# A change to a kernel

A Trainium2 kernel in raw Bass. Each change is traced through the code before it is run; then its result is given, and at the end why.

## The inputs

The reference program's inputs, by name, type and shape:

~~~text
x: float32 [8, 256, 256]
ctx_2048: float32 [8, 64, 256]
mask_Bx1xSxS2_ff0: float32 [8, 1, 256, 64]
mask_BxS2_ik0: int32 [8, 64]
L0_xattn_Wq: float32 [256, 256]
L0_xattn_bq: float32 [256]
L0_xattn_Wk: float32 [256, 64]
L0_xattn_bk: float32 [64]
L0_xattn_Wv: float32 [256, 64]
L0_xattn_bv: float32 [64]
L0_xattn_Wo: float32 [256, 256]
L0_xattn_bo: float32 [256]
L0_xattn_gamma: float32 [256]
L0_xattn_beta: float32 [256]
L1_xattn_q_w: float32 [256, 256]
L1_xattn_q_b: float32 [256]
L1_xattn_kv_w: float32 [256, 512]
L1_xattn_kv_b: float32 [512]
L1_xattn_out_w: float32 [256, 256]
L1_xattn_out_b: float32 [256]
L1_xattn_postnorm_w: float32 [256]
L1_xattn_mlp_w1: float32 [256, 1024]
L1_xattn_mlp_b1: float32 [1024]
L1_xattn_mlp_w2: float32 [1024, 256]
L1_xattn_mlp_b2: float32 [256]
L2_xattn_w_q: float32 [256, 256]
L2_xattn_w_k: float32 [256, 256]
L2_xattn_w_v: float32 [256, 256]
L2_xattn_w_o: float32 [256, 256]
L2_xattn_alpha: float32 []
L3_xattn_ln1_scale: float32 [256]
L3_xattn_ln1_offset: float32 [256]
L3_xattn_wq1: float32 [256, 2048]
L3_xattn_bq1: float32 [2048]
L3_xattn_wk1: float32 [256, 2048]
L3_xattn_bk1: float32 [2048]
L3_xattn_wv1: float32 [256, 2048]
L3_xattn_bv1: float32 [2048]
L3_xattn_wo1: float32 [2048, 256]
L3_xattn_bo1: float32 [256]
L3_xattn_bias_k1: float32 [1, 1, 16, 128]
L3_xattn_bias_v1: float32 [1, 1, 16, 128]
L3_xattn_ln2_scale: float32 [256]
L3_xattn_ln2_offset: float32 [256]
L3_xattn_wq2: float32 [256, 2048]
L3_xattn_bq2: float32 [2048]
L3_xattn_wk2: float32 [256, 2048]
L3_xattn_bk2: float32 [2048]
L3_xattn_wv2: float32 [256, 2048]
L3_xattn_bv2: float32 [2048]
L3_xattn_wo2: float32 [2048, 256]
L3_xattn_bo2: float32 [256]
L3_xattn_bias_k2: float32 [1, 1, 16, 128]
L3_xattn_bias_v2: float32 [1, 1, 16, 128]
L3_xattn_ln_mlp_scale: float32 [256]
L3_xattn_ln_mlp_offset: float32 [256]
L3_xattn_w_fc1: float32 [256, 1024]
L3_xattn_b_fc1: float32 [1024]
L3_xattn_w_fc2: float32 [1024, 256]
L3_xattn_b_fc2: float32 [256]
~~~

## The kernel

This version passes the check below. Parts that the changes do not touch are left out, as marked.

~~~python
from contextlib import ExitStack
import numpy as np
import concourse.bass as bass
from concourse import mybir
F32 = mybir.dt.float32
I32 = mybir.dt.int32
F32R = mybir.dt.float32r
BF16 = mybir.dt.bfloat16
ALU = mybir.AluOpType
ACT = mybir.ActivationFunctionType
X = mybir.AxisListType.X
PARTS = ((0, 0), (0, 1), (1, 0))
# ... lines 13 to 18 left out
P = 128
D = 256
KT = D // P
B = 8
S = 256
# ... lines 24 to 29 left out
H0, G0, D0 = 32, 8, 8
# ... lines 31 to 42 left out
QC = CH // P
# ... lines 44 to 66 left out
        self.sem, self.steps, self.per, self.k = sem(name), list(steps), len(steps), 0
# ... lines 68 to 80 left out
        self.sem, self.per, self.seed = sem(name), per, per + 1
# ... lines 82 to 88 left out
        self.sem, self.per, self.seed = earlier.sem, per, earlier.end(iterations)
# ... lines 90 to 94 left out
def build(nc, io, out):
    ctx = ExitStack()
    with ctx:
        def sem(name):
            return ctx.enter_context(nc.semaphore(name))
        def sb(name, shape, dt=F32, where=ctx):
            return where.enter_context(nc.sbuf_tensor(name, shape, dt))
        ps = ctx.enter_context(nc.psum_tensor("ps", [P, 8, 512], F32))
# ... lines 103 to 132 left out
        l0 = ExitStack()
        w0 = sb("w0", [P, 1664], where=l0)
        kbd = sb("kbd", [P, KT, B, 4 * SC], where=l0)
        vbd = sb("vbd", [P, B * G0, 2, 2 * D0], where=l0)
        maski = sb("maski", [P, B * SC], I32, where=l0)
        mask0 = sb("mask0", [P, NQ, SC], where=l0)
        ones = sb("ones", [P, P], where=l0)
        qp0 = [sb(f"qp0_{n}", [P, KT, S], F32R, where=l0) for n in ("high", "low")]
        kp0 = [sb(f"kp0_{n}", [P, KT, 4 * SC], F32R, where=l0) for n in ("high", "low")]
        p0 = [sb(f"p0_{u}", [P, 1024], where=l0) for u in range(4)]
        mx0 = [sb(f"mx0_{u}", [P, H0 // 2], where=l0) for u in range(4)]
        pT0 = [sb(f"pT0_{t}", [P, 8, P], where=l0) for t in range(2)]
        oT0 = [sb(f"oT0_{t}", [P, 2 * P], where=l0) for t in range(2)]
        ri0 = sb("ri0", [P, H0], where=l0)
# ... lines 147 to 153 stand in the diff
        xg0 = sb("xg0", [P, D], where=l0)
        l0.close()
        l1 = ExitStack()
        stack = lambda name, t, keys: sb(f"{name}1_{t}", [STACK_ROWS, H1, keys], BF16, where=l1)
        qs1, ks1 = ([stack(name, t, keys) for t in (1, 2)] for name, keys in (("qs", S), ("ks", KEYS1)))
        pT1 = [[sb(f"pT1_{t}_{r}", [P, 2 * S], where=l1) for r in range(PIECES)] for t in range(2)]
        vt1 = [sb(f"vt1_{t}", [P, 3, H1, 2 * D1], where=l1) for t in range(2)]
        oT1 = sb("oT1", [P, QUADS, S], where=l1)
        ao1 = sb("ao1", [P, QT_B, D], where=l1)
        aoT1 = sb("aoT1", [P, KT, S], where=l1)
        xb1 = sb("xb1", [P, QT_B, D], where=l1)
# ... lines 165 to 171 stand in the diff
        pt1 = {n: [sb(f"{n}p1_{t}", [P, 3, KT, S], BF16, where=l1) for t in range(2)] for n in "qk"}
        oz1 = sb("oz1", [3 * H1, KEYS1], BF16, where=l1)
        l1p = ExitStack()
        tc1 = sb("tc1", [P, KT, C], where=l1p)
        pc1 = sb("pc1", [P, 3, KT, C], BF16, where=l1p)
        l1p.close()
        mp1 = sb("mp1", [QT_B * H1, 2, P], BF16, where=l1)
        y1 = sb("y1", [P, QT_B, D], where=l1)
        n1 = sb("n1", [P, QT_B, D], where=l1)
        l1.close()
        attn01.close()
        mlp1 = ExitStack()
        def mlp_tiles(m, raw_a, raw_b, where):
            part = lambda name, shape: [sb(f"{name}{m}_{c}", shape, F32R, where=where) for c in ("high", "low")]
# ... lines 186 to 223 left out
        cp3 = [sb(f"cp3_{n}", [P, KT, C], F32R, where=prep) for n in ("high", "low")]
        wh3 = [sb(f"wh3_{t}", [P, SPLIT], F32R, where=prep) for t in range(2)]
        wl3 = [sb(f"wl3_{t}", [P, SPLIT], F32R, where=prep) for t in range(2)]
        kh = [sb(f"kh_{n}", [P, C], F32R, where=prep) for n in ("high", "low")]
        vh = [sb(f"vh_{n}", [P, C], F32R, where=prep) for n in ("high", "low")]
# ... lines 229 to 245 left out
        dma_x, dma_xT0, dma_xT, dma_c, dma_rowv, dma_w0, dma_w1, dma_w2, dma_m, dma_k, dma_m1, dma_m3 = [
            sem(f"loaded_{n}") for n in ("x", "xT_first", "xT", "ctx", "row_vectors", "w0", "w1", "w2", "masks", "consts", "mlp1", "mlp3")]
        dma_bun = [sem(f"loaded_heads_{t}") for t in range(BUNS)]
        dma_out = sem("stored_out")
        ppe = Steps(sem, "prep_pe", ["k0", "v0", "v1"])
        pdv = Steps(sem, "prep_dve", ["ones", "k0", "v0", "m1", "v1"])
        ppo = Steps(sem, "prep_pool", ["zeros"])
        def tallies(stage, owned, **per):
            return {k: Tally(sem, f"{stage}_{k}", n, owned) for k, n in per.items()}
        def counting_on(stage, **names):
# ... lines 256 to 262 stand in the diff
        E1 = tallies("l1_pe", own_pe, k_ctx=1, q=1, k=1, v=1, scores=UNITS, max_turned=1, pieces=QUADS * PIECES, heads=QUADS,
                     heads_back=2, heads_turned=1, projected=1, normed_turned=1)
        A1 = tallies("l1_act", own_act, q=1, k=1, q_high=1, k_high=1, v=1, max_high=1, weights=QUADS * PIECES, heads=QUADS,
                     heads_turned=1, normed_turned=1, k_ctx=1, k_ctx_high=1)
        D1t = tallies("l1_dve", own_dve, maxima=UNITS, max_low=1, inverse=2, heads=2, sums=1, squares=2,
                      mean=1, normed=1)
        G1 = tallies("l1_pool", own_pool, k_ctx_rest=1, k_ctx_mid=1, k_ctx_low=1, rows=2, values_zero=2, values_ones=2, q_rest=1, k_rest=1, q_mid=1, k_mid=1, q_low=1, k_low=1, values=1,
                     mask=1, bias=1, root=1)
        dma_part = [sem(f"stored_parts_{t}") for t in range(2)]
        dma_part_ctx = sem("stored_parts_ctx")
        dma_stack = [sem(f"loaded_stacks_{t}") for t in range(3)]
# ... lines 274 to 278 left out
        AM = [mlp_counts(A1, B, gelu=("weights", FT), h_high=("heads", FT), xc=("heads_turned", QC), wa_high=("q_high", 4))]
        DM = [mlp_counts(D1t, B, h_low=("maxima", FT), wa_low=("inverse", 4), wb_high=("squares", 4), x_high=("sums", 1),
                         stats=("heads", QC), mean=("mean", QC), eps=("normed", QC), normed=("max_low", QC))]
        DM[0].update(mlp_counts(G1, B, first=("k_ctx_rest", QC), rows=("k_ctx_mid", QC)))
        GM = [mlp_counts(G1, B, x_low=("q_low", 1), wb_low=("k_low", 4), root=("root", QC), xb=("bias", QC))]
        for of, steps in ((EM, dict(up=FT, down=QC, turned=QC)), (AM, dict(gelu=FT, h_high=FT, xc=QC, wa_high=4)),
                          (DM, dict(h_low=FT, wa_low=4, wb_high=4, x_high=1, stats=QC, mean=QC, eps=QC, normed=QC, first=QC, rows=QC)),
                          (GM, dict(x_low=1, wb_low=4, root=QC, xb=QC))):
            turns = lambda k: 1 if k in ("wa_high", "wa_low", "wb_high", "wb_low") else NCH
            of.append({k: LaterTally(of[0][k], turns(k) if k not in ("turned", "xc", "stats", "mean", "eps", "normed", "root") else 0, per)
                       for k, per in steps.items()})
        E2 = mlp_counts(E1, B, keys=("q", 1), keys_q=("k", 1), values=("v", 1), values_out=("max_turned", 2), turned=("pieces", 1),
                        scores=("heads_turned", 1), weights_turned=("projected", 1), out=("normed_turned", 1))
        A2 = mlp_counts(A1, B, keys=("q", 1), keys_q=("k", 1), values=("k_high", 1), values_out=("v", 2), turned=("max_high", 1),
                        weights=("normed_turned", 1), weights_turned=("k_ctx_high", 1))
# ... lines 294 to 300 left out
        AH["ctx_high"] = Tally(sem, "heads_act_ctx_high", 1, own_act)
# ... lines 302 to 304 left out
        E3 = tallies("attn_pe", own_pe, normed=2, scores=2, turned_a=2, turned_b=2, out=2)
# ... lines 306 to 329 left out
        def steps0(order):
            for turn in range(-3, B + 3):
                for word in order.split():
                    step, per = word[0], 4 if word[0] in PER_UNIT else 2 if word[0] in PER_TILE else 1
                    n = int(word[1:]) + per * turn
                    if 0 <= n < per * B:
                        yield step, n // per, n % per
# ... lines 337 to 384 left out
            def wait(t, i, k=0):
                sp.wait_ge(t.sem, t.at(i, k))
                settle(sp)
# ... lines 388 to 465 left out
        def _(pe):
# ... lines 467 to 487 left out
            def wait(t, i, k=0):
                pe.wait_ge(t.sem, t.at(i, k))
# ... lines 490 to 496 left out
            def queries0(i):
# ... lines 498 to 501 left out
                last.then_inc(E0["q"].sem, 1)
            def scores0(i, u):
                t, hf = u // 2, u % 2
                if u == 0:
                    wait(D0t["q_low"], i)
                    wait(G0s["k_low"], i)
                wait(D0t["masked"], i, u - 2)
# ... lines 509 to 513 left out
                last.then_inc(E0["scores"].sem, 1)
            def turn0(i, u):
                wait(A0["weights"], i, u)
                wait(A0["high"], i, u - 1)
                for half, name in ((0, "a"), (1, "b")):
                    if half:
                        wait(A0["heads_out"], i, u - 1)
# ... lines 521 to 523 left out
                    last.then_inc(E0[f"turned_{name}"].sem, 1)
            def values0(i, u):
                wait(A0["high"], i, u)
                for c in range(2):
                    for j in range(4):
                        blk = 8 * (u % 2) + 4 * c + j
                        g = 4 * ((blk // 2) % 2) + blk // 4
                        last = mm(ps[32 * j:32 * j + 32, 5, c * P:(c + 1) * P],
                                  vbd[:, i * G0 + g, :, :].rearrange("p h d -> p (h d)"), pT0[u % 2][:, 4 * c + j, :], start=True, stop=True)
                last.then_inc(E0["values"].sem, 1)
            def heads0(i, k):
                wait(A0["heads_out"], i, k)
                if k % 2 == 0:
                    wait(D0t["heads"], i, k // 2 - 1)
                for c in range(2):
# ... lines 539 to 545 stand in the diff
                    last = tr(ps[:, 7, kt * P:(kt + 1) * P], xn0[c][:, kt * P:(kt + 1) * P], ident)
                last.then_inc(E0["normed_turned"].sem, 1)
            def heads_turned0(i, c):
                wait(D0t["heads"], i, c)
                wait(A0["normed_turned"], i, c - 1)
                if i == c == 0:
                    wait(D0t["q_low"], 1)
                for kt in range(KT):
                    last = tr(ps[:, 7, kt * P:(kt + 1) * P], ao0[:, kt * P:(kt + 1) * P], ident)
                last.then_inc(E0["heads_turned"].sem, 1)
            def projected0(i, c):
                wait(A0["heads_turned"], i, c)
                for kt in range(KT):
                    last = mm(ps[:, 7, 0:D], aoT0[:, kt, :], wt(w0, W0, "wo")[:, kt, :], start=kt == 0, stop=kt == KT - 1)
                last.then_inc(E0["projected"].sem, 1)
# ... lines 561 to 568 left out
            def early1(i):
                wait(D0t["masked"], B - 1, 2 + i)
# ... lines 571 to 583 left out
            for step, i, k in steps0("T1 N-2 S4 V1 H-1 S5 P-1 B0 B1 T2 S6 V2 N-1 T3 H0 S7 V3 P0 T4 Q2 B2 V4 B3"):
                if step == "Q":
                    if i == 1:
                        wait(D0t["q_low"], 0)
                        pe.wait_ge(dma_xT, 16)
                    elif i:
                        wait(D0t["sums"], i - 2, 0)
# ... lines 591 to 626 left out
            def piece1(i, p):
# ... lines 628 to 632 left out
                wait(A1["weights"], i, p - 3)
# ... lines 634 to 644 left out
            def values1(i, g):
                pT = pT1[(QUADS * i + g) % 2]
                wait(A1["heads"], i, g - 1)
                wait(A1["weights"], i, g * PIECES + 4)
# ... lines 649 to 667 left out
            def projected1(i):
                wait(A1["heads_turned"], i)
# ... lines 670 to 679 left out
            for n in SLOTS:
                for move, i, k in slot(n):
# ... lines 682 to 693 left out
                    elif move == "K":
# ... lines 695 to 697 left out
                        if in_range(n - 2):
                            wait(D1t["sums"], n - 2)
# ... lines 700 to 709 left out
                    elif move == "B0":
                        if in_range(n + 3):
                            wait(A1["k"], n + 3)
                        elif in_range(n - 2):
                            wait(D1t["sums"], n - 2)
                        heads_back1(i, 0)
                    elif move == "B1":
                        if in_range(n - 2):
                            wait(A1["normed_turned"], n - 2)
# ... lines 719 to 756 left out
            def move2(move, k):
                if move == "K" or move == "V":
# ... lines 759 to 766 left out
                    last.then_inc(E2["keys" if move == "K" else "values"].sem, 1)
                elif move == "Q":
# ... lines 769 to 773 left out
                    last.then_inc(E2["keys_q"].sem, 1)
                elif move == "W":
# ... lines 776 to 781 left out
                    last.then_inc(E2["values_out"].sem, 1)
                elif move == "X":
# ... lines 784 to 789 left out
                    last.then_inc(E2["turned"].sem, 1)
                elif move == "S":
                    wait(A2["turned"], k)
                    wait(A2["weights"], k - 1)
# ... lines 794 to 796 left out
                    last.then_inc(E2["scores"].sem, 1)
                elif move == "T":
                    wait(A2["weights"], k)
                    wait(A2["weights_turned"], k - 1)
                    wait(AM[0]["gelu"], min(k // QC + 1, NCH - 1), FT - 1)
                    tr(ps[0:SC, 0, 0:P], p2[k % 2][:, :], ident).then_inc(E2["weights_turned"].sem, 1)
                elif move == "O":
                    wait(A2["weights_turned"], k)
                    wait(D2["rows"], k - 1)
                    mm(ps[:, 1, 0:D], pT2[k % 2][:, :], v2[:, k // QT_B, :], start=True, stop=True).then_inc(E2["out"].sem, 1)
            def mlp_down(m, w, i, first):
# ... lines 808 to 810 left out
                for f in range(FT):
# ... lines 812 to 819 left out
                    for t in tiles:
                        high, low = (h[:, f, t * P:(t + 1) * P] for h in w["h"])
# ... lines 822 to 836 left out
            pe.wait_ge(A1["normed_turned"].sem, A1["normed_turned"].end(B))
            pe.wait_ge(D1t["normed"].sem, D1t["normed"].end(B))
# ... lines 839 to 874 left out
            def bias_row(a):
                wait(DH["bias_sum"], (a + 1) * H3 - 1)
                mm(ps[:, 7, 0:D], const("minus_half").broadcast_to([P, P]), vs3[:, :], start=True, stop=True).then_inc(EH["rest"].sem, 1)
            def first_normed(a, k):
# ... lines 879 to 881 left out
                last.then_inc(E3["normed"].sem, 1)
# ... lines 883 to 900 left out
            def attend(a):
                def wait(t, i, k):
                    pe.wait_ge(t.sem, t.at(i, k + a * B * t.per))
                def turn_normed(i, k, first=False):
# ... lines 905 to 915 left out
                    last.then_inc(E3["normed"].sem, 1)
                def scores(i, k):
# ... lines 918 to 924 left out
                    last.then_inc(E3["scores"].sem, 1)
                def turn(i, k):
                    t = k % 2
                    wait(G3["weights"], i, k)
                    p = pn3[t][:, :, :].rearrange("p h k -> p (h k)")
                    for half, name in ((0, "a"), (1, "b")):
# ... lines 931 to 934 left out
                        last.then_inc(E3[f"turned_{name}"].sem, 1)
                def rows_out(i, k, half):
# ... lines 937 to 943 left out
                    if half:
                        last.then_inc(E3["out"].sem, 1)
# ... lines 946 to 982 left out
        def _(act):
            def copy(o, x, bias=0.0, scale=1.0):
                return nc.scalar.activation(o, x, ACT.Identity, bias=bias, scale=scale)
# ... lines 986 to 989 left out
            def wait(t, i, k=0):
                act.wait_ge(t.sem, t.at(i, k))
# ... lines 992 to 994 left out
            def keys_ctx1():
                act.wait_ge(dma_xT, 16)
                wait(E1["k_ctx"], 0)
                for mt in range(KT):
                    last = copy(tc1[:, mt, :], ps[:, 4 + mt, :], bias=pvec("L1_bk", mt))
                last.then_inc(A1["k_ctx"].sem, 1)
                wait(A1["k_ctx"], 0)
                copy(pc1[:, 0, :, :], tc1[:, :, :]).then_inc(A1["k_ctx_high"].sem, 1)
            def queries0(i):
                wait(E0["q"], i)
                wait(E0["scores"], i, -1)
                for mt in range(KT):
                    last = copy(qp0[0][:, mt, :], ps[:, 7, mt * S:(mt + 1) * S], bias=pvec("L0_bq", mt))
                last.then_inc(A0["q_high"].sem, 1)
            def own1(i, kind, bank):
# ... lines 1010 to 1012 left out
                for mt in range(KT):
                    last = copy(t1[kind][:, mt, :], ps[:, bank, mt * S:(mt + 1) * S], bias=pvec(f"L1_b{kind}", mt))
# ... lines 1015 to 1018 left out
                copy(pt1[kind][i % 2][:, 0, :, :], t1[kind][:, :, :]).then_inc(A1[f"{kind}_high"].sem, 1)
            def weights0(i, u):
                wait(G0s["shifted"], i, u)
                exp(p0[u][:, :], p0[u][:, :]).then_inc(A0["weights"].sem, 1)
            def turned0(i, u):
                wait(E0["values"], i, u - 2)
                for half, name in ((0, "a"), (1, "b")):
                    wait(E0[f"turned_{name}"], i, u)
                    last = copy(pT0[u % 2][:, 4 * half:4 * half + 4, :], ps[:, 4 + half, :].rearrange("p (k n) -> p k n", k=4))
                last.then_inc(A0["high"].sem, 1)
            def heads_out0(i, u):
# ... lines 1030 to 1035 stand in the diff
                    last = copy(xT[:, kt, bass.ds(i * S + c * P, P)], ps[:, 7, kt * P:(kt + 1) * P],
                                pvec("L0_beta", kt), pvec("L0_gamma", kt))
                last.then_inc(A0["normed_turned"].sem, 1)
            def heads_columns0(i, c):
                wait(E0["heads_turned"], i, c)
                wait(E0["projected"], i, c - 1)
# ... lines 1042 to 1048 stand in the diff
                        keys_ctx1()
                elif step == "C":
                    turned0(i, k)
                elif step == "E":
                    weights0(i, k)
                elif step == "O":
                    heads_out0(i, k)
                    if i == B - 1 and k == 1:
                        own1(0, "q", 0)
# ... lines 1058 to 1063 stand in the diff
                        own1(1, "q", 2)
                        own1(1, "k", 3)
            def weights1(i, p):
                g, r = p // PIECES, p % PIECES
                quad = QUADS * i + g
                wait(E1["pieces"], i, p)
                if quad >= 2:
                    wait(E1["heads"], i, g - 2)
                exp(pT1[quad % 2][r][:, :], ps[:, 2 + (QUADS * PIECES * i + p) % 3, :], scale=SCALE1).then_inc(A1["weights"].sem, 1)
            def heads1(i, g):
                wait(E1["heads"], i, g)
                if i and g == 0:
                    wait(E1["heads_back"], i - 1, 1)
                copy(oT1[:, g, :], ps[:, 5, 0:S]).then_inc(A1["heads"].sem, 1)
            def columns1(step, i, bank, o, **scaled):
                wait(E1[step], i)
                for kt in range(KT):
                    last = copy(o(kt), ps[:, bank, kt * S:(kt + 1) * S], **{name: pvec(v, kt) for name, v in scaled.items()})
                last.then_inc(A1[step].sem, 1)
            def values1(i):
# ... lines 1084 to 1088 left out
                copy(vt1[i % 2][:, 0:2, :, 0:D1], ps[:, 7, :].rearrange("p (t h d) -> p t h d", t=QT_B, h=H1)
                     ).then_inc(A1["v"].sem, 1)
            def maxima_high1(i):
# ... lines 1092 to 1094 left out
                copy(mp1[:, 0, :], ps[0:QT_B * H1, 7, 0:P]).then_inc(A1["max_high"].sem, 1)
# ... lines 1096 to 1125 left out
            def move2(move, k):
                if move in "kv":
                    step = "keys" if move == "k" else "values"
                    wait(E2[step], 0)
# ... lines 1130 to 1132 left out
                elif move == "q":
                    wait(E2["keys_q"], 0)
# ... lines 1135 to 1137 left out
                elif move == "w":
                    wait(E2["values_out"], 0, k)
                    copy(v2[:, 4 * k:4 * k + 4, :].rearrange("p b n -> p (b n)"), ps[0:SC, 6:8, :].rearrange("p k n -> p (k n)"),
                         scale=alpha[0:SC, :]).then_inc(A2["values_out"].sem, 1)
                elif move == "x":
                    wait(E2["turned"], k)
                    wait(E2["scores"], k - 2)
                    copy(x2T[k % 2][:, :, :], ps[:, 6, 0:D].rearrange("p (k n) -> p k n", k=KT)
                         ).then_inc(A2["turned"].sem, 1)
                elif move == "e":
                    wait(D2["shift"], k)
                    wait(E2["weights_turned"], k - 2)
                    wait(D2["sum"], k - 2)
                    exp(p2[k % 2][:, :], ps[:, 7, 0:SC], bias=sm2[k % 2][:, 0:1], scale=SCALE2
                        ).then_inc(A2["weights"].sem, 1)
                elif move == "c":
                    wait(E2["weights_turned"], k)
                    wait(E2["out"], k - 2)
                    copy(pT2[k % 2][:, :], ps[0:SC, 0, 0:P]).then_inc(A2["weights_turned"].sem, 1)
            def mlp_weights(m, w, n):
                cols = slice(n * F // 4, (n + 1) * F // 4)
                copy(w["wa"][0][:, :, cols], w["raw_a"][:, :, cols]).then_inc(AM[m]["wa_high"].sem, 1)
            def mlp_gelu(m, w, loaded, func):
# ... lines 1161 to 1164 left out
                for i in range(NCH):
                    for f in range(FT):
# ... lines 1167 to 1172 left out
                        copy(w["h"][0][:, f, :], w["hf"][f % 2][:, :]).then_inc(AM[m]["h_high"].sem, 1)
# ... lines 1174 to 1178 left out
            act.wait_ge(E1["normed_turned"].sem, E1["normed_turned"].end(B))
            act.wait_ge(D1t["normed"].sem, D1t["normed"].end(B))
# ... lines 1181 to 1184 left out
            def rounded(m, part):
# ... lines 1186 to 1190 left out
                copy(wh3[m % 2][:, cols], bun[m % BUNS][:, cols]).then_inc(AH["rounded"].sem, 1)
            def own_high(m, name, bank, column, o):
                wait(EH[name], m)
                wait(DH["differences"], m)
                copy(o[:, :], ps[:, bank, :], bias=db3[m % 2][:, column:column + 1]).then_inc(AH["own_high"].sem, 1)
# ... lines 1196 to 1206 left out
            def first_normed(a, k):
                wait(E3["normed"], a * B, k)
                copy(hT[k][:, :, :], ps[:, 4 * k, 0:D].rearrange("p (k n) -> p k n", k=KT)).then_inc(A3["normed"].sem, 1)
            def heads_of(a):
                first, end = a * H3, (a + 1) * H3
                copy(cp3[0][:, :, :], cT[:, :, :]).then_inc(AH["ctx_high"].sem, 1)
# ... lines 1213 to 1232 left out
            def attend(a):
                def wait(t, i, k):
                    act.wait_ge(t.sem, t.at(i, k + a * B * t.per))
                def normed(i, k):
                    wait(E3["normed"], i, k)
                    wait(E3["scores"], i, k - 2)
                    copy(hT[k % 2][:, :, :], ps[:, 6, 0:D].rearrange("p (k n) -> p k n", k=KT)).then_inc(A3["normed"].sem, 1)
                def weights(i, k):
                    wait(D3t["shifted"], i, k)
                    exp(p3[k % 2][:, :, :], p3[k % 2][:, :, :], scale=SCALE3).then_inc(A3["weights"].sem, 1)
                def copied(i, k):
                    wait(E3["out"], i, k - 1)
                    for half, name in ((0, "a"), (1, "b")):
                        wait(E3[f"turned_{name}"], i, k)
                        copy(pT3[half][:, :, :], ps[:, 4 + half, :].rearrange("p (k n) -> p k n", k=4)
                             ).then_inc(A3[f"copied_{name}"].sem, 1)
                def batch(i, left=NQ):
                    for k in range(2):
# ... lines 1251 to 1258 left out
                        for move, n in feed(a, i, k):
                            if move == "A":
                                act.wait_ge(dma_m3, 32)
                                act.wait_ge(E3["scores"].sem, E3["scores"].at(B + 3, 1))
# ... lines 1263 to 1270 left out
            for a in range(2):
# ... lines 1272 to 1276 left out
                else:
                    act.wait_ge(E3["out"].sem, attn_end(E3["out"], 0))
# ... lines 1279 to 1285 left out
        def _(dve):
# ... lines 1287 to 1310 left out
            def mask_row0():
                v.tensor_scalar(mask1[:, :], maski[:, :], 0.0, MASKED, ALU.is_equal, ALU.mult).then_inc(pdv.sem, pdv.did("m1"))
            def values_ctx1():
                dve.wait_ge(ppe.sem, ppe.now(0, "v1"))
                for e in range(2):
                    heads = vc1[:, :, :, :].rearrange("p b (g e r) d -> p (b g) e r d", e=2, r=2)[:, :, e]
                    v.tensor_scalar(heads[:, :, :, D1:D1 + 1],
                                    const("half", e).unsqueeze(2).unsqueeze(3).broadcast_to([P, B * H1 // 4, 2, 1]),
                                    1.0, None, ALU.mult)
                    last = v.tensor_scalar(heads[:, :, :, 0:D1],
                                           ps[:, 0:4, :].rearrange("p k (g e r d) -> p (k g) e r d", e=2, r=2, d=D1)[:, :, e],
                                           const("half", e), None, ALU.mult)
                last.then_inc(pdv.sem, pdv.did("v1"))
            def wait(t, i, k=0):
                dve.wait_ge(t.sem, t.at(i, k))
            def own(t, i, k, ins):
                ins.then_inc(t.sem, 1)
                dve.wait_ge(t.sem, t.at(i, k))
            def queries0(i):
                wait(A0["q_high"], i)
                for mt in range(KT):
                    last = v.scalar_tensor_tensor(qp0[1][:, mt, :], ps[:, 7, mt * S:(mt + 1) * S], pvec("L0_bq", mt),
                                                  qp0[0][:, mt, :].bitcast(F32), ALU.add, ALU.subtract)
                last.then_inc(D0t["q_low"].sem, 1)
            def maxima0(i, u):
                t, hf = u // 2, u % 2
                wait(E0["scores"], i, u)
                wait(E0["turned_b"], i, u - 4)
                p = p0[u][:, :].rearrange("p (h k) -> p h k", k=SC)
                own(D0t["masked"], i, u, v.tensor_tensor(
                    p, ps[:, 2 * hf:2 * hf + 2, :].rearrange("p j (h k) -> p (j h) k", k=SC),
                    mask0[:, bass.ds(2 * i + t, 1), :].broadcast_to([P, H0 // 2, SC]), ALU.add))
                v.tensor_reduce(mx0[u][:, :], p, X, ALU.max).then_inc(D0t["maxima"].sem, 1)
# ... lines 1344 to 1360 stand in the diff
                own(D0t["inverse"], i, c, v.reciprocal(ri0[:, :].unsqueeze(2), av[:, :, D0:D0 + 1]))
                wait(E0["heads_turned"], i, c - 1)
                for kt in range(KT):
                    last = v.tensor_tensor(
                        ao0[:, kt * P:(kt + 1) * P].rearrange("p (j h d) -> p j h d", j=4, h=4),
                        av[:, :, 0:D0].rearrange("p (j k h) d -> p j k h d", j=4, k=2)[:, :, kt],
                        ri0[:, :].rearrange("p (j k h) -> p j k h", j=4, k=2)[:, :, kt].unsqueeze(3).broadcast_to([P, 4, 4, D0]),
                        ALU.mult)
                last.then_inc(D0t["heads"].sem, 1)
            for step, i, k in steps0("N-2 Q1 H-1 M4 Y-1 H0 N-1 M5 M6 Y0 M7"):
# ... lines 1371 to 1379 left out
                elif step == "H":
# ... lines 1381 to 1383 left out
                elif step == "N":
                    normed0(i, k)
# ... lines 1386 to 1392 left out
            def heads_out1(i, t):
# ... lines 1394 to 1396 left out
                if i:
                    wait(E1["heads_turned"], i - 1)
                v.tensor_tensor(ao1[:, t, :].rearrange("p (h d) -> p h d", h=H1), av[:, :, 0:D1],
                                ri1[:, t, :].unsqueeze(2).broadcast_to([P, H1, D1]), ALU.mult).then_inc(D1t["heads"].sem, 1)
            def residual1(i):
                wait(E1["projected"], i)
                wait(G1["bias"], i)
                own(D1t["sums"], i, 0, v.tensor_tensor(y1[:, :, :], ps[:, 6, :].rearrange("p (t n) -> p t n", t=QT_B), xb1[:, :, :],
                                                       ALU.add))
# ... lines 1406 to 1408 left out
                v.tensor_scalar(ms1[:, 1, :], ms1[:, 0, :], 1.0 / D, EPS1, ALU.mult, ALU.add).then_inc(D1t["mean"].sem, 1)
            def normed1(i):
                wait(G1["root"], i)
                if i:
                    wait(E1["normed_turned"], i - 1)
                for t in range(QT_B):
                    last = v.tensor_scalar(n1[:, t, :], y1[:, t, :], ms1[:, 2, t:t + 1], None, ALU.mult)
                last.then_inc(D1t["normed"].sem, 1)
            def maxima_low1(i):
                wait(A1["max_high"], i)
                v.tensor_tensor(mp1[:, 1, :], ps[0:QT_B * H1, 7, 0:P], mp1[:, 0, :], ALU.subtract).then_inc(D1t["max_low"].sem, 1)
# ... lines 1420 to 1436 left out
            def mlp_normed(i, t):
# ... lines 1438 to 1442 left out
                v.tensor_scalar(mv[:, 2:3], mv[:, 1:2], EPS3, None, ALU.add).then_inc(DM[1]["eps"].sem, 1)
# ... lines 1444 to 1446 left out
                                ).then_inc(DM[1]["normed"].sem, 1)
# ... lines 1448 to 1453 left out
            def move2(move, k):
                sm = sm2[k % 2]
                if move == "m":
                    wait(E2["scores"], k)
                    wait(A2["weights"], k - 2)
                    wait(D2["rows"], k - 2)
                    own(D2["maxima"], k, 0, v.tensor_reduce(sm[:, 3:4], ps[:, 7, 0:SC], X, ALU.max, negate=True))
                    v.tensor_scalar(sm[:, 0:1], sm[:, 3:4], SCALE2, None, ALU.mult).then_inc(D2["shift"].sem, 1)
                elif move == "s":
                    wait(A2["weights"], k)
                    own(D2["sum"], k, 0, v.tensor_reduce(sm[:, 1:2], p2[k % 2][:, :], X, ALU.add))
                    v.reciprocal(sm[:, 2:3], sm[:, 1:2]).then_inc(D2["inverse"].sem, 1)
                elif move == "y":
                    wait(E2["out"], k)
                    wait(D2["inverse"], k)
                    v.scalar_tensor_tensor(xr[:, k, :], ps[:, 1, 0:D], sm[:, 2:3], xr[:, k, :], ALU.mult, ALU.add).then_inc(D2["rows"].sem, 1)
# ... lines 1470 to 1477 left out
            def mlp_rows(m, w, loaded):
# ... lines 1479 to 1485 left out
                for i in range(NCH):
# ... lines 1487 to 1494 left out
                    for t in range(QC):
# ... lines 1496 to 1502 left out
                        v.tensor_tensor(rows, ps[:, 2 + t, D:2 * D], rows, ALU.add).then_inc(DM[m]["rows"].sem, 1)
# ... lines 1504 to 1507 left out
            def own_low(m, name, k, bank, parts):
                wait(AH["own_high"], m, k)
                v.scalar_tensor_tensor(parts[1][:, :], ps[:, bank, :], db3[m % 2][:, k:k + 1], parts[0][:, :].bitcast(F32),
                                       ALU.add, ALU.subtract).then_inc(DH[name].sem, 1)
            def head_columns(m):
# ... lines 1513 to 1519 left out
                v.tensor_tensor_reduce(uv3[:, :], w[:, WQ + 1:WQ + 1 + LN_ROW], so3[:, LN_ROW:2 * LN_ROW], 1.0, 0.0,
                                       ALU.mult, ALU.add, w[:, WQ:WQ + 1]).then_inc(DH["offset"].sem, 1)
# ... lines 1522 to 1528 left out
            def centre(m):
                w = bun[m % BUNS]
                wait(GH["scaled"], m)
# ... lines 1532 to 1538 left out
            def heads_of(a, early):
# ... lines 1540 to 1542 left out
                v.tensor_tensor(cp3[1][:, :, :], cT[:, :, :], cp3[0][:, :, :].bitcast(F32), ALU.subtract).then_inc(DH["ctx_low"].sem, 1)
# ... lines 1544 to 1564 left out
            def attend(a):
                def wait(t, i, k):
                    dve.wait_ge(t.sem, t.at(i, k + a * B * t.per))
# ... lines 1568 to 1572 left out
                def stats(i, k):
# ... lines 1574 to 1578 left out
                    v.tensor_scalar(mv[:, 2:3], mv[:, 1:2], EPS3, None, ALU.add).then_inc(D3t["eps"].sem, 1)
                def normed(i, k):
                    mv = mv3[k % 2]
                    wait(G3["root"], i, k)
                    wait(E3["normed"], i, k - 2)
                    v.tensor_scalar(hn[k % 2][:, 1:D], rows(i, k)[:, 1:D], mv[:, 0:1], mv[:, 3:4], ALU.subtract, ALU.mult
                                    ).then_inc(D3t["normed"].sem, 1)
                def shifted(i, k):
                    t = k % 2
                    wait(E3["scores"], i, k)
                    sc = ps[:, 2 * t:2 * t + 2, :].rearrange("p c (h k) -> p (c h) k", k=SC)
                    own3("max", i, k, v.tensor_reduce(mx3[t][:, :], sc, X, ALU.max, negate=True))
                    wait(G3["weights"], i, k - 2)
# ... lines 1592 to 1594 left out
                def inverse(i, k):
                    t = k % 2
                    wait(A3["weights"], i, k)
                    wait(G3["weights"], i, k - 2)
                    own3("sum", i, k, v.tensor_reduce(sm3[t][:, :], p3[t][:, :, :], X, ALU.add))
                    v.reciprocal(sm3[t][:, :], sm3[t][:, :]).then_inc(D3t["inverse"].sem, 1)
                def residual(i, k):
                    wait(E3["out"], i, k)
                    wait(G3["bias"], i, k)
                    v.tensor_tensor(rows(i, k), ps[:, 7, 0:D], xb3[k % 2][:, :], ALU.add).then_inc(D3t["rows"].sem, 1)
# ... lines 1605 to 1644 left out
            for a in range(2):
                if a == 1:
                    dve.wait_ge(E3["out"].sem, attn_end(E3["out"], 0))
# ... lines 1648 to 1653 left out
            dve.wait_ge(E3["out"].sem, attn_end(E3["out"], 1))
            mlp_rows(1, m3, dma_m3)
        @block.gpsimd
        def _(pool):
# ... lines 1658 to 1668 left out
            def wait(t, i, k=0):
                pool.wait_ge(t.sem, t.at(i, k))
# ... lines 1671 to 1674 left out
            def parts1(i, kind):
                x, parts = t1[kind][:, :, :], pt1[kind][i % 2]
                wait(A1[f"{kind}_high"], i)
                alone1(G1[f"{kind}_rest"], i, 0, g.tensor_tensor(x, x, parts[:, 0, :, :], ALU.subtract))
                alone1(G1[f"{kind}_mid"], i, 0, g.tensor_copy(parts[:, 1, :, :], x))
                g.tensor_tensor(parts[:, 2, :, :], x, parts[:, 1, :, :], ALU.subtract).then_inc(G1[f"{kind}_low"].sem, 1)
            def keys0(i):
                wait(E0["scores"], i, -1)
                settle(pool)
                k = kbd[:, :, bass.ds(i, 1), :].rearrange("p k o n -> p k (o n)")
                g.tensor_copy(kp0[0][:, :, :], k).then_inc(G0s["k_high"].sem, 1)
                wait(G0s["k_high"], i)
                settle(pool)
                g.tensor_tensor(kp0[1][:, :, :], k, kp0[0][:, :, :].bitcast(F32), ALU.subtract).then_inc(G0s["k_low"].sem, 1)
            def shift0(i, u):
                wait(D0t["maxima"], i, u)
                p = p0[u][:, :].rearrange("p (h k) -> p h k", k=SC)
                g.tensor_tensor(p, p, mx0[u][:, :].unsqueeze(2).broadcast_to([P, H0 // 2, SC]), ALU.subtract).then_inc(G0s["shifted"].sem, 1)
            def keys_ctx1():
                wait(A1["k_ctx_high"], 0)
                g.tensor_tensor(tc1[:, :, :], tc1[:, :, :], pc1[:, 0, :, :], ALU.subtract).then_inc(G1["k_ctx_rest"].sem, 1)
                wait(G1["k_ctx_rest"], 0)
                settle(pool)
                g.tensor_copy(pc1[:, 1, :, :], tc1[:, :, :]).then_inc(G1["k_ctx_mid"].sem, 1)
                wait(G1["k_ctx_mid"], 0)
# ... lines 1700 to 1706 stand in the diff
                settle(pool)
                g.tensor_tensor(xq(i, c), xg0[:, :], prow("L0_beta"), ALU.add).then_inc(G0s["rows"].sem, 1)
            def bias0(i, c):
                wait(D0t["sums"], i, c - 2)
                settle(pool)
                g.tensor_tensor(xb0[c][:, :], xq(i, c), prow("L0_bo"), ALU.add).then_inc(G0s["bias"].sem, 1)
            def root0(i, c):
                wait(D0t["eps"], i, c)
                root(mv0[c][:, 3:4], mv0[c][:, 2:3]).then_inc(G0s["root"].sem, 1)
            def mask_row1(i, *own_work):
# ... lines 1717 to 1720 left out
                alone1(G1["mask"], i, 0, g.tensor_copy(
                    ks1[i % 3][MASK_ROW:MASK_ROW + 1, :, S:KEYS1],
                    mask1[MASK_ROW:MASK_ROW + 1, i * SC:(i + 1) * SC].unsqueeze(1).broadcast_to([1, H1, SC])))
            pool.wait_ge(pdv.sem, pdv.now(0, "k0"))
            for step, i, k in steps0("R-2 G-4 K1 M2 X0 G-3 M3 R-1 M4 M5 X1"):
# ... lines 1726 to 1759 left out
            def bias1(i):
                if i:
                    wait(D1t["sums"], i - 1)
                g.tensor_tensor(xb1[:, :, :], xr[:, QT_B * i:QT_B * (i + 1), :], prow("L1_bo").unsqueeze(1).broadcast_to([P, QT_B, D]),
                                ALU.add).then_inc(G1["bias"].sem, 1)
# ... lines 1765 to 1790 left out
            def mlp_input_low(m, w, i):
                wait(DM[m]["x_high"], i)
                high, low = w["x"][i % 2]
                x = xc3[:, :, :] if m else nT[:, :, i * CH:(i + 1) * CH]
                g.tensor_tensor(low[:, :, :], x, high[:, :, :].bitcast(F32), ALU.subtract).then_inc(GM[m]["x_low"].sem, 1)
# ... lines 1796 to 1800 left out
            def mlp_low(m, w, bias):
# ... lines 1802 to 1805 left out
                for i in range(NCH):
                    for t in range(QC):
# ... lines 1808 to 1814 left out
                        g.tensor_tensor(w["xb"][t % 2][:, :], xr[:, i * QC + t, :], prow(bias), ALU.add).then_inc(GM[m]["xb"].sem, 1)
            pool.wait_ge(E1["normed_turned"].sem, E1["normed_turned"].end(B))
            pool.wait_ge(D1t["normed"].sem, D1t["normed"].end(B))
            pool.wait_ge(A1["normed_turned"].sem, A1["normed_turned"].end(B))
# ... lines 1819 to 1824 left out
            def scale(m):
                wait(DH["offset"], m)
                w = bun[m % BUNS][:, WQ + 1:WQ + 1 + D]
                g.tensor_tensor(w, w, so3[:, 0:D], ALU.mult).then_inc(GH["scaled"].sem, 1)
            def attend(a):
                def wait(t, i, k):
                    pool.wait_ge(t.sem, t.at(i, k + a * B * t.per))
# ... lines 1832 to 1834 left out
                def weights(i, k):
                    t = k % 2
                    wait(D3t["inverse"], i, k)
                    wait(E3["turned_b"], i, k - 2)
                    g.tensor_tensor(pn3[t][:, :, :], p3[t][:, :, 0:SC], sm3[t][:, :].unsqueeze(2).broadcast_to([P, H3, SC]), ALU.mult
                                    ).then_inc(G3["weights"].sem, 1)
                def bias(i, k):
                    wait(D3t["rows"], i, k - 2)
                    settle(pool)
                    g.tensor_tensor(xb3[k % 2][:, :], xq(i, k), vs3[:, :], ALU.add).then_inc(G3["bias"].sem, 1)
# ... lines 1845 to 1883 left out
            for a in range(2):
# ... lines 1885 to 1888 left out
                else:
                    pool.wait_ge(E3["out"].sem, attn_end(E3["out"], 0))
# ... lines 1891 to 1896 left out
            pool.wait_ge(E3["out"].sem, attn_end(E3["out"], 1))
# ... lines 1898 to 1912 left out
        np.eye(P, dtype=f), (rows[:, None] // D0 % 4 == np.arange(4)).astype(f) * f(SCALE0),
# ... lines 1914 to 1964 left out
~~~

## The check

Each version is built for the chip and then run in the instruction-level simulator with its race detector on. The run must end, and the outputs must be finite and agree with the reference within bounds. A version can fail by a data race, a semaphore race, a deadlock, NaN or inf, wrong values, a read of memory that it has not written, or a refusal by the build. The simulator fills memory that was never written with NaN and refuses most reads of bytes that still belong to an earlier tile.

## Change 1, to the kernel above

~~~diff
--- before.py
+++ after.py
@@ -147,7 +147,7 @@
         ao0 = sb("ao0", [P, D], where=l0)
         aoT0 = sb("aoT0", [P, KT, P], where=l0)
         xb0 = [sb(f"xb0_{t}", [P, D], where=l0) for t in range(2)]
-        y0 = sb("y0", [P, D], where=l0)
+        y0 = [sb(f"y0_{t}", [P, D], where=l0) for t in range(2)]
         st0 = sb("st0", [P, 6], where=l0)
         mv0 = [sb(f"mv0_{t}", [P, 4], where=l0) for t in range(2)]
         xn0 = [sb(f"xn0_{t}", [P, D], where=l0) for t in range(2)]
@@ -165,7 +165,7 @@
         sq1 = sb("sq1", [P, D], where=l1)
         ri1 = sb("ri1", [P, QT_B, H1], where=l1)
         ms1 = sb("ms1", [P, 3, QT_B], where=l1)
-        sb("beside_l0", [P, 96], where=l1)
+        sb("beside_l0", [P, 352], where=l1)
         qs1, ks1 = [stack("qs", 0, S)] + qs1, [stack("ks", 0, KEYS1)] + ks1
         nm1 = [sb(f"nm1_{t}", [P, QT_B, H1], where=l1) for t in range(2)]
         t1 = {n: sb(f"{n}1", [P, KT, S], where=l1) for n in "qk"}
@@ -256,7 +256,7 @@
             return {k: LaterTally(stage[name], B, 1) for k, name in names.items()}
         own_pe, own_act, own_dve, own_pool = [], [], [], []
         E0 = tallies("l0_pe", own_pe, q=1, scores=4, turned_a=4, turned_b=4, values=4, heads=4, heads_turned=2, projected=2, normed_turned=2)
-        A0 = tallies("l0_act", own_act, q_high=1, heads_out=4, weights=4, high=4, heads_turned=2, normed_turned=2)
+        A0 = tallies("l0_act", own_act, q_high=1, heads_out=4, weights=4, high=4, heads_turned=2, normed_turned=2, normalised=2)
         D0t = tallies("l0_dve", own_dve, q_low=1, masked=4, maxima=4, inverse=2, heads=2, sums=2, stats=2,
                       mean=2, eps=2, normed=2)
         G0s = tallies("l0_pool", own_pool, k_high=1, k_low=1, shifted=4, root=2, scaled=2, rows=2, bias=2)
@@ -539,7 +539,7 @@
                     last = tr(ps[:, 6, (2 * (k % 2) + c) * P:(2 * (k % 2) + c + 1) * P], oT0[k % 2][:, c * P:(c + 1) * P], ident)
                 last.then_inc(E0["heads"].sem, 1)
             def normed_turned0(i, c):
-                wait(D0t["normed"], i, c)
+                wait(A0["normalised"], i, c)
                 if c == 0 and i + 2 < B:
                     wait(D0t["q_low"], i + 2)
                 for kt in range(KT):
@@ -1030,6 +1030,11 @@
                 wait(E0["values"], i, u)
                 wait(E0["heads"], i, u - 2)
                 copy(oT0[u % 2][:, :], ps[:, 5, 0:2 * P]).then_inc(A0["heads_out"].sem, 1)
+            def normed0(i, c):
+                wait(D0t["normed"], i, c)
+                wait(E0["normed_turned"], i, c - 2)
+                wait(G0s["scaled"], i, c - 2)
+                copy(xn0[c][:, :], y0[c][:, :], mv0[c][:, 1:2], mv0[c][:, 3:4]).then_inc(A0["normalised"].sem, 1)
             def normed_columns0(i, c):
                 wait(E0["normed_turned"], i, c)
                 for kt in range(KT):
@@ -1042,7 +1047,7 @@
                 for kt in range(KT):
                     last = copy(aoT0[:, kt, :], ps[:, 7, kt * P:(kt + 1) * P], bias=pvec("L0_bv", kt))
                 last.then_inc(A0["heads_turned"].sem, 1)
-            for step, i, k in steps0("Q1 O0 C1 N-2 H-1 O1 E2 C2 E3 O2 N-1 C3 H0 E4 O3 E5 C4"):
+            for step, i, k in steps0("Q1 O0 R-2 C1 N-2 H-1 O1 E2 C2 R-1 E3 O2 N-1 C3 H0 E4 O3 E5 C4"):
                 if step == "Q":
                     queries0(i)
                     if i == 0:
@@ -1058,6 +1063,8 @@
                         own1(0, "k", 1)
                 elif step == "N":
                     normed_columns0(i, k)
+                elif step == "R":
+                    normed0(i, k)
                 elif step == "H":
                     heads_columns0(i, k)
                     if i == B - 1 and k == 1:
@@ -1344,17 +1351,16 @@
             def sums0(i, c):
                 wait(E0["projected"], i, c)
                 wait(G0s["bias"], i, c)
-                own(D0t["sums"], i, c, v.tensor_tensor(y0[:, :], ps[:, 7, 0:D], xb0[c][:, :], ALU.add))
-                own(D0t["stats"], i, c, v.bn_stats(st0[:, :], y0[:, :]))
+                wait(A0["normalised"], i, c - 2)
+                own(D0t["sums"], i, c, v.tensor_tensor(y0[c][:, :], ps[:, 7, 0:D], xb0[c][:, :], ALU.add))
+                own(D0t["stats"], i, c, v.bn_stats(st0[:, :], y0[c][:, :]))
                 settle(dve)
                 own(D0t["mean"], i, c, v.bn_aggr(mv0[c][:, 0:2], st0[:, :]))
                 v.tensor_scalar(mv0[c][:, 2:3], mv0[c][:, 1:2], EPS0, None, ALU.add).then_inc(D0t["eps"].sem, 1)
             def normed0(i, c):
                 wait(G0s["root"], i, c)
-                wait(E0["normed_turned"], i, c - 2)
-                wait(G0s["scaled"], i, c - 2)
-                v.scalar_tensor_tensor(xn0[c][:, :], y0[:, :], mv0[c][:, 0:1], mv0[c][:, 3:4].broadcast_to([P, D]), ALU.subtract, ALU.mult
-                                       ).then_inc(D0t["normed"].sem, 1)
+                v.tensor_scalar(mv0[c][:, 1:2], mv0[c][:, 0:1], mv0[c][:, 3:4], -1.0, ALU.mult, ALU.mult
+                                ).then_inc(D0t["normed"].sem, 1)
             def heads0(i, c):
                 wait(E0["heads"], i, 2 * c + 1)
                 av = ps[:, 6, :].rearrange("p (h d) -> p h d", d=2 * D0)
@@ -1700,7 +1706,7 @@
                 settle(pool)
                 g.tensor_tensor(pc1[:, 2, :, :], tc1[:, :, :], pc1[:, 1, :, :], ALU.subtract).then_inc(G1["k_ctx_low"].sem, 1)
             def rows0(i, c):
-                wait(D0t["normed"], i, c)
+                wait(A0["normalised"], i, c)
                 wait(G0s["rows"], i, c - 1)
                 g.tensor_tensor(xg0[:, :], xn0[c][:, :], prow("L0_gamma"), ALU.mult).then_inc(G0s["scaled"].sem, 1)
                 wait(G0s["scaled"], i, c)
~~~

### Trace

1. The diff, in order.
 - `y0` becomes two [P, 256] tiles; layer 0 grows by 1024 bytes per partition.
 - `beside_l0` goes from 96 to 352 words, also +1024 bytes.
 - `A0` gains `normalised=2`, one more semaphore, in `own_act`.
 - PE `normed_turned0` waits `A0["normalised"]` instead of `D0t["normed"]`.
 - ACT gains `normed0`: reads `y0[c]`, `mv0[c]` columns 1 and 3, writes `xn0[c]`.
 - ACT's order gains `R-2` and `R-1`, with a dispatch arm.
 - DVE `sums0` waits `normalised` at c-2 and uses `y0[c]`; DVE `normed0` writes only `mv0[c][:, 1:2]`.
 - Pool `rows0` waits `normalised`.

2. Arithmetic. Before: (y - mean) * r. Now column 1 becomes mean * r * -1, and `copy(xn0[c], y0[c], mv0[c][:, 1:2], mv0[c][:, 3:4])` binds bias, then scale, giving r*y - mean*r. The Trainium skill states that an ACTIVATE computes func(scale * in + bias) with [128,1] operands allowed and a single rounding in that affine. All operands are fp32 in SBUF, legal on both engines. The difference is fp32 rounding. This closes.

3. Seeds. `self.seed = per + 1` makes the first trip's numbers, for per 2, at(0,-2)=2, at(0,-1)=3, at(0,0)=4; a middle trip i=3, c=1 is 6+2+3=11; the last, (7,1), is 19. The key is passed through the same `tallies(..., own_act, ...)` as its neighbours; ACT alone increments it. DVE waits (0,0-2)=2, met by the seed of 3, and (7,1-2)=17, which is (6,1). The seeding lines are left out. Printed semaphore families add to less than the 256 on the core, of which some are reserved.

4. Tile `mv0[c]`. Is column 1 overwritten while eps still reads it? Eps reads it and increments `eps`; Pool's root waits `eps`; DVE `normed0` waits `G0s["root"]`. Closed by that chain. Can `bn_aggr` of the next batch overwrite columns 0:2 under ACT's read? `wait(A0["normalised"], i, c - 2)` names the previous batch, same c, and precedes it. Pool's next write of column 3 follows the next `eps`, so it follows that wait. ACT's read of column 3 is ordered: root, DVE normed, ACT.

5. Tiles `y0` and `xn0`. DVE writes `y0[c]` with `own` waiting for completion; ACT reads after `normed(i,c)`; the next write waits `normalised`. For `xn0[c]`, ACT waits `E0["normed_turned"]` and `G0s["scaled"]` at c-2, both readers. PE and Pool read after `normalised(i,c)`. No unordered pair.

6. Bank 7. PE's normed transpose overwrites the projected sums DVE reads. DVE sums(i,c) completes before `normed(i,c)`, then ACT's increment, then PE. The order survives transitively, as does `wait(D0t["q_low"], i + 2)` for queries.

7. The `R` word. Pool already uses `R-2` and `R-1`, consistent with two roots per batch, so `R` should be in `PER_TILE`; its line is left out. Turn t then gives ACT (t-1,0) and (t-1,1), each ahead of its `N`.

8. Deadlock, middle turn t=3. ACT R-2 is (2,0): DVE normed(2,0) opens DVE's turn and needs root(2,0), Pool's first step; scaled(1,0) comes from Pool G-4 next, whose `normalised(1,0)` was issued in turn 2. PE N-2 then proceeds. ACT R-1 is (2,1): DVE N-1 follows M4, Y-1 and H0. Y-1 needs PE projected(2,1), which needs ACT H-1, already issued. H0 needs PE heads(3,1), which needs ACT O1, already issued. C2 before R-1 needs PE T2, which needs E2 and high(3,1), both earlier. Root(2,1) follows Pool M3, whose maxima came from DVE's previous turn. Scaled(1,1) needs `normalised(1,1)`, from turn 2. No cycle. In the first turns, R words with negative n are skipped.

9. Last turns. In turn 8 ACT runs H-1 = (7,1), then `own1(1, "q", 2)` and `own1(1, "k", 3)`, and only then R-1 = (7,1). Could those wait for PE work placed after PE's N-1, or Pool work after rows0(7,1)? Either would hang. `early1(i)` waits only `masked(B-1, 2+i)`, available from turn 6, which suggests an early place, but its call and Pool's `parts1` placement are left out. Printed lines show no cycle; this stays a residual risk.

10. Aliasing with layer 1. D=256, H0=32 and p0 width 1024 give SC=64. Layer 0 before `y0` is 6656+16384+8192+2048+4096+512+4096+4096+16384+256+8192+2048+128+1024+1024+2048 = 77184. Adding `y0`, `st0`, `mv0`, `xn0` and `xg0` brings its end to 82400. Taking H1=16, D1=16 and five pieces (inferred from shapes), layer 1 before the pad is 81048; the pad of 1408 then ends at 82464, which exceeds 82400. The old pair was 81376 and 81440, the same 64-byte margin, so the early layer-1 tiles stay outside.

11. Which layer-1 writers land on ACT's new accesses? `y0` spans 77184 to 79232, under `aoT1` and `xb1`; `xn0` spans 79328 to 81376, under `xb1`, `sq1`, `ri1`, `ms1`. ACT writes `aoT1` itself, behind PE work dependent on later ACT weights. Pool writes `xb1` after its own rows0, which waited `normalised(7,1)`, if `bias1` comes after that loop as printed. DVE's `sq1`, `ri1`, `ms1` belong to steps after layer-1 heads, which need ACT weights issued after R. The 1 KiB growth cannot be set against the full SBUF total because outer tiles are left out; the layer-1 part is about 128 KB.

12. Weighing. The riskiest new access is ACT's read of `y0[c]` and `mv0[c]` against DVE's rewrite one batch later, closed by `wait(A0["normalised"], i, c - 2)`. An open item is the hidden placement around turn 8, where a hang is possible but not shown. The forecast is that the version passes.

Verdict before the run: it passes the check (chance of passing: 80 in 100).

### Result

The version passed the check. It also gave the right result on a Trainium2 chip.

## Why change 1 passed

A near version failed with a data race:

~~~text
RaceCondition: Single-core race (core 0)
WRITE(xg0) without proper synchronization with prior op WRITE(qs1_0) that updates loaded_stacks_0 to 16, but this WRITE only waited on loaded_stacks_0 >= 0. The prior op is SDMA packets on HWDGE queue of SP (qSPDynamicHW) engines 0,1,2,3,4,5,6,7,8,9,10,11,12,13,14,15 (#17 on engine 0).
Prior Instruction I-73 :  SP DMACopy out=[dt.bfloat16@qs1_0_set+393216:[[4096, 1], [256, 16], [1, 256]]] in=[dt.bfloat16@oz1_set:[[320, 16], [1, 1], [1, 256]]] queue=qSPDynamicHW mode=Copy oob_is_err=True cce_op=AluOpType.bypass single_packet=False ant_dge_precooked=False  update:S[loaded_stacks_0]+=16
[cut]
~~~

From that version to this one:

~~~diff
--- before.py
+++ after.py
@@ -166,5 +166,5 @@
         ri1 = sb("ri1", [P, QT_B, H1], where=l1)
         ms1 = sb("ms1", [P, 3, QT_B], where=l1)
-        sb("beside_l0", [P, 96], where=l1)
+        sb("beside_l0", [P, 352], where=l1)
         qs1, ks1 = [stack("qs", 0, S)] + qs1, [stack("ks", 0, KEYS1)] + ks1
         nm1 = [sb(f"nm1_{t}", [P, QT_B, H1], where=l1) for t in range(2)]
~~~

The easiest place to break is the boundary between layer 0 and the layer-1 tiles used early. Both stacks start at the same address. Doubling `y0` moves `xg0` to bytes 81376–82400 of each partition, counted from that address. The layer-1 tiles before the pad end at 81048, with H1=16 taken from the message's row of 4096 elements and five pieces inferred.

With `sb("beside_l0", [P, 96], where=l1)` the next tile, `qs1_0`, starts at 81440 and shares 960 bytes with `xg0`. The near version has exactly that. Its message names an SP DMA filling `qs1_0` from `oz1` and Pool's later write of `xg0`, which "only waited on loaded_stacks_0 >= 0".

No semaphore orders Pool's later writes of `xg0` against these early stack loads, so disjoint addresses are the only protection. `[P, 352]` puts `qs1_0` at 82464, 64 bytes past `xg0`, the same margin as before the change (81440 against 81376). The rule comes from the code's layout and the message.

The new cross-engine reads hold through `wait(A0["normalised"], i, c - 2)` in `sums0`, and through the PE and Pool waits on `normalised`.

The trace in hindsight. The forecast was right. Step 10 decided it: its totals 77184, 82400, 81048 and 82464, and the unchanged 64-byte margin, all recount. It shows that early tiles must stay outside, though step 12 ranked the `y0`/`mv0` rewrite as the riskiest access and left the pad out. Step 3 rested on left-out seeding lines, step 7 on the unseen `PER_TILE`, step 10 on inferred D1 and piece count, and step 11 partly on unseen layer-1 order. The pass settles step 9's doubt about a hang around turn 8, the full SBUF total, and the layer-1 overlaps of step 11 under the checker. The chip run gave the right result too.

To carry over. When a tile grows in one scratch scope and another scope reuses the same addresses, add up both in bytes. Check that the tiles used early in the second scope still start past the end of the first, since no semaphore may order them.
